# Rebalancing both layernorms, the first-layer state split and the mask build across the Pool, Activation and Vector engines

A Trainium2 kernel in raw Bass, reviewed for correctness before it was run.

## The reference

~~~python
import numpy as np
import jax
import jax.numpy as jnp
def _softmax(x, axis=-1):
    return jax.nn.softmax(x, axis=axis)
def _gelu(x):
    return jax.nn.gelu(x, approximate=True)
def _silu(x):
    return jax.nn.silu(x)
def _sigmoid(x):
    return jax.nn.sigmoid(x)
def _layernorm(x, axis=-1, eps=1e-05):
    m = jnp.mean(x, axis=axis, keepdims=True)
    v = jnp.var(x, axis=axis, keepdims=True)
    return (x - m) / jnp.sqrt(v + eps)
def _scatter_add(tgt, idx, src, axis=0):
    return tgt.at[idx].add(src)
def _segment_sum(src, seg, n):
    return jax.ops.segment_sum(src, seg, n)
kernel_name = 'mk_adj_preln_d2_adj_r2_6b0c4a'
def setup_inputs(seed: int=0):
    np.random.seed(seed)
    _w = jnp.asarray
    def _rec_inputs():
        import jax
        import jax.numpy as jnp
        _gk = jax.random.key(seed)
        x = -0.0002928 + 1 * jax.random.normal(jax.random.fold_in(_gk, 1), (16, 512, 128), jnp.float32)
        _a = jax.random.bernoulli(jax.random.fold_in(_gk, 2), 0.015625, (16, 512, 512))
        adj = _a.astype(jnp.int32)
        return (x, adj)
    x, adj = _rec_inputs()
    def _L0_gnn_setup():
        import jax, jax.numpy as jnp
        import numpy as np
        OUT = 128
        NUM_LAYERS = 3
        def _gru_cell(inp, h, w_ih, w_hh, b_ih, b_hh):
            gi = inp @ w_ih.T + b_ih
            gh = h @ w_hh.T + b_hh
            i_r, i_z, i_n = jnp.split(gi, 3, axis=-1)
            h_r, h_z, h_n = jnp.split(gh, 3, axis=-1)
            r = jax.nn.sigmoid(i_r + h_r)
            z = jax.nn.sigmoid(i_z + h_z)
            n = jnp.tanh(i_n + r * h_n)
            return (1.0 - z) * n + z * h
        key = jax.random.key(seed)
        ks = jax.random.split(key, 8)
        B, N, D = (32, 256, 128)
        x = jax.random.normal(ks[0], (B, N, D), dtype=jnp.float32)
        adj = jax.random.randint(ks[1], (B, N, N), 0, 2, dtype=jnp.int32)
        s = 1.0 / np.sqrt(OUT)
        weight = jax.random.uniform(ks[2], (NUM_LAYERS, OUT, OUT), jnp.float32, -s, s)
        w_ih = jax.random.uniform(ks[3], (3 * OUT, OUT), jnp.float32, -s, s)
        w_hh = jax.random.uniform(ks[4], (3 * OUT, OUT), jnp.float32, -s, s)
        b_ih = jax.random.uniform(ks[5], (3 * OUT,), jnp.float32, -s, s)
        b_hh = jax.random.uniform(ks[6], (3 * OUT,), jnp.float32, -s, s)
        return {'x': x, 'adj': adj, 'weight': weight, 'w_ih': w_ih, 'w_hh': w_hh, 'b_ih': b_ih, 'b_hh': b_hh}
    _L0_gnn_all = _L0_gnn_setup()
    _L0_gnn_in = {k: v for k, v in _L0_gnn_all.items() if k in ('weight', 'w_ih', 'w_hh', 'b_ih', 'b_hh')}
    del _L0_gnn_all
    def _L1_gnn_setup():
        import jax, jax.numpy as jnp
        import numpy as np
        B, S, DIN, DOUT = (8, 1024, 128, 128)
        ALPHA = 0.2
        NEG = -9000000000000000.0
        key = jax.random.key(seed)
        k1, k2, k3, k4 = jax.random.split(key, 4)
        x = jax.random.normal(k1, (B, S, DIN), dtype=jnp.float32)
        adj = jax.random.randint(k2, (B, S, S), 0, 2, dtype=jnp.int32)
        limW = float(np.sqrt(6.0 / (DIN + DOUT)))
        lima = float(np.sqrt(6.0 / (2 * DOUT + 1)))
        W = jax.random.uniform(k3, (DOUT, DIN), jnp.float32, -limW, limW)
        a = jax.random.uniform(k4, (1, 2 * DOUT), jnp.float32, -lima, lima)
        return {'x': x, 'adj': adj, 'W': W, 'a': a}
    _L1_gnn_all = _L1_gnn_setup()
    _L1_gnn_in = {k: v for k, v in _L1_gnn_all.items() if k in ('W', 'a')}
    del _L1_gnn_all
    return {'x': x, 'adj': adj, 'L0_gnn_weight': _L0_gnn_in['weight'], 'L0_gnn_w_ih': _L0_gnn_in['w_ih'], 'L0_gnn_w_hh': _L0_gnn_in['w_hh'], 'L0_gnn_b_ih': _L0_gnn_in['b_ih'], 'L0_gnn_b_hh': _L0_gnn_in['b_hh'], 'L1_gnn_W': _L1_gnn_in['W'], 'L1_gnn_a': _L1_gnn_in['a']}
def reference(x, adj, L0_gnn_weight, L0_gnn_w_ih, L0_gnn_w_hh, L0_gnn_b_ih, L0_gnn_b_hh, L1_gnn_W, L1_gnn_a):
    import jax
    import jax.numpy as jnp
    def _L0_gnn_ref(x, adj, weight, w_ih, w_hh, b_ih, b_hh):
        import jax, jax.numpy as jnp
        import numpy as np
        OUT = 128
        NUM_LAYERS = 3
        def _gru_cell(inp, h, w_ih, w_hh, b_ih, b_hh):
            gi = inp @ w_ih.T + b_ih
            gh = h @ w_hh.T + b_hh
            i_r, i_z, i_n = jnp.split(gi, 3, axis=-1)
            h_r, h_z, h_n = jnp.split(gh, 3, axis=-1)
            r = jax.nn.sigmoid(i_r + h_r)
            z = jax.nn.sigmoid(i_z + h_z)
            n = jnp.tanh(i_n + r * h_n)
            return (1.0 - z) * n + z * h
        A = (adj != 0).astype(x.dtype)
        h = x
        L = weight.shape[0]
        for i in range(L):
            m = jnp.einsum('bnd,de->bne', h, weight[i])
            aggr = jnp.einsum('bst,bsd->btd', A, m)
            h = _gru_cell(aggr, h, w_ih, w_hh, b_ih, b_hh)
        return h
    def _L1_gnn_ref(x, adj, W, a):
        import jax, jax.numpy as jnp
        import numpy as np
        B, S, DIN, DOUT = (8, 1024, 128, 128)
        ALPHA = 0.2
        NEG = -9000000000000000.0
        h = jnp.einsum('bsf,of->bso', x, W)
        a1 = a[0, :DOUT]
        a2 = a[0, DOUT:]
        f_i = h @ a1
        f_j = h @ a2
        e = f_i[:, :, None] + f_j[:, None, :]
        e = jnp.where(e >= 0, e, ALPHA * e)
        att = jnp.where(adj > 0, e, NEG)
        att = jax.nn.softmax(att, axis=2)
        h_prime = jnp.einsum('bij,bjo->bio', att, h)
        return h_prime
    h = jnp.maximum(_layernorm(x, axis=-1), 0.0)
    x = x + _L0_gnn_ref(h, adj, L0_gnn_weight, L0_gnn_w_ih, L0_gnn_w_hh, L0_gnn_b_ih, L0_gnn_b_hh)
    h = jnp.maximum(_layernorm(x, axis=-1), 0.0)
    x = x + _L1_gnn_ref(h, adj, L1_gnn_W, L1_gnn_a)
    return x
_drawn_inputs = setup_inputs
def setup_inputs(seed=0):
    import zlib
    import numpy as np
    out = dict(_drawn_inputs(seed))
    spreads = {}
    factors = {}
    for name, (base, spread) in spreads.items():
        noise = np.random.default_rng([zlib.crc32(name.encode()), seed]).standard_normal(out[name].shape)
        drawn = base * np.exp(spread * noise) if base else spread * noise
        out[name] = jnp.asarray(drawn.astype(out[name].dtype))
    for name, factor in factors.items():
        out[name] = (out[name] * factor).astype(out[name].dtype)
    return out
~~~

## The kernel before

This version passed the check below.

~~~python
from contextlib import ExitStack
import concourse.bass as bass
from concourse import mybir
F32 = mybir.dt.float32
F32R = mybir.dt.float32r
BF16 = mybir.dt.bfloat16
I32 = mybir.dt.int32
ALU = mybir.AluOpType
ACT = mybir.ActivationFunctionType
P = 128
RING = 4
EPS = 1e-5
SLOPE = 0.2
NEG = -2.0 ** 53
def graph_block(nc, x, adj, weight, w_ih, w_hh, b_ih, b_hh, W, a, out):
    B, N, D = x.shape
    C = N // P
    LAYERS = weight.shape[0]
    assert D == P and LAYERS == 3 and C == 4
    GA, GB = LAYERS, LAYERS + 1
    ITERATIONS = B + GB
    def on(i, place):
        return not isinstance(i, int) or 0 <= i - place < B
    def through(i, s):
        if isinstance(i, int):
            return sum(on(j, t) for j in range(i + 1) for t in (2, 1, 0) if j < i or t >= s)
        return i * 3 - s
    def before(i, s):
        return through(i, s) - on(i, s) if isinstance(i, int) else i * 3 - s - 1
    with ExitStack() as ctx:
        def sb(name, shape, dt=F32):
            return ctx.enter_context(nc.sbuf_tensor(name, shape, dt))
        def bank(name):
            return ctx.enter_context(nc.psum_tensor(name, [P, 512], F32))
        def sem(name):
            return ctx.enter_context(nc.semaphore(name))
        ident = sb("ident", [P, P])
        ones = sb("ones", [P, P])
        halves = sb("halves", [P, C])
        wih_in = sb("wih_in", [P, 3, D])
        whh_in = sb("whh_in", [P, 3, D])
        wl_in = sb("wl_in", [P, LAYERS, D])
        w_in = sb("w_in", [P, D])
        vec_in = sb("vec_in", [8, D])
        vecs = sb("vecs", [P, 8])
        wihT = sb("wihT", [P, 3 * D])
        wlT = sb("wlT", [P, LAYERS, D])
        whT = sb("whT", [P, 3 * D])
        whh_hi = sb("whh_hi", [P, 3 * D], F32R)
        whh_lo = sb("whh_lo", [P, 3 * D], F32R)
        wi_hi = sb("wi_hi", [P, LAYERS, 3 * D], F32R)
        wi_lo = sb("wi_lo", [P, LAYERS, 3 * D], F32R)
        wT = sb("wT", [P, D + 1])
        wa = sb("wa", [P, 2])
        wa2 = sb("wa2", [P, P])
        bsum = sb("bsum", [P, 3])
        bias = sb("bias", [P, 3])
        adj_raw = sb("adj_raw", [P, 2, C, N], I32)
        x_ring = sb("x_ring", [P, RING, C, D])
        A_ring = sb("A_ring", [P, RING, C, N], F32R)
        neg_ring = sb("neg_ring", [P, RING, C, N], BF16)
        st1 = sb("st1", [P, C, 6])
        mv1 = sb("mv1", [P, C, 2])
        ve1 = sb("ve1", [P, C])
        rstd1 = sb("rstd1", [P, C])
        xn = sb("xn", [P, C, D])
        h0 = sb("h0", [P, C, D])
        nat_hi = [sb(f"nat_hi{s}", [P, C, D], F32R) for s in range(LAYERS)]
        nat_lo = [sb(f"nat_lo{s}", [P, C, D], F32R) for s in range(LAYERS)]
        hT = [sb(f"hT{s}", [P, N]) for s in range(LAYERS + 1)]
        hT_hi = [sb(f"hT_hi{s}", [P, N], F32R) for s in range(LAYERS)]
        hT_lo = [sb(f"hT_lo{s}", [P, N], F32R) for s in range(LAYERS)]
        agg_hi = sb("agg_hi", [P, N], F32R)
        agg_lo = sb("agg_lo", [P, N], F32R)
        hnb = sb("hnb", [P, N])
        tr = sb("tr", [P, N])
        tz = sb("tz", [P, N])
        gn = sb("gn", [P, N])
        rv = sb("rv", [P, N])
        npre = sb("npre", [P, N])
        diff = sb("diff", [P, N])
        zd = sb("zd", [P, N])
        x2 = sb("x2", [P, 2, C, D])
        st2 = sb("st2", [P, C, 6])
        mv2 = sb("mv2", [P, C, 2])
        ve2 = sb("ve2", [P, C])
        rstd2 = sb("rstd2", [P, C])
        h2n = sb("h2n", [P, C, D])
        h2T = sb("h2T", [P, N])
        hp = sb("hp", [P, C, D + 1])
        g = sb("g", [P, C, N])
        gmax = sb("gmax", [P, C])
        top = sb("top", [P, C])
        ltop = sb("ltop", [P, C])
        nb1 = sb("nb1", [P, C])
        nb2 = sb("nb2", [P, C])
        e1 = sb("e1", [P, 2, N])
        e2 = sb("e2", [P, 2, N])
        prob = sb("prob", [P, C, N])
        psums = sb("psums", [P, C])
        rsum = sb("rsum", [P, C])
        probT = sb("probT", [P, 2, C, P])
        out_sb = sb("out_sb", [P, C, D])
        X, R, Z, HN, IN = (bank(n) for n in ("X", "R", "Z", "HN", "IN"))
        G0, G1, G2 = (bank(n) for n in ("G0", "G1", "G2"))
        w_loaded = sem("w_loaded")
        alone = sem("alone")
        x_loaded, adj_loaded, stored = sem("x_loaded"), sem("adj_loaded"), sem("stored")
        consts = sem("consts")
        ident_zero = sem("ident_zero")
        w_turned = sem("w_turned")
        w_copied = sem("w_copied")
        wi_made = sem("wi_made")
        wi_split_hi = sem("wi_split_hi")
        ready_w = sem("ready_w")
        mv1_done, eps1_done, rstd1_done = sem("mv1_done"), sem("eps1_done"), sem("rstd1_done")
        st1_done, xn_done, h0_done = sem("st1_done"), sem("xn_done"), sem("h0_done")
        nat0_hi, nat0_lo = sem("nat0_hi"), sem("nat0_lo")
        A_done, neg_done = sem("A_done"), sem("neg_done")
        agg_mm, hn_mm, r_mm, z_mm, in_mm = (sem(n) for n in ("agg_mm", "hn_mm", "r_mm", "z_mm", "in_mm"))
        agg_hi_done, agg_lo_done = sem("agg_hi_done"), sem("agg_lo_done")
        hnb_done, tr_done, tz_done, gn_done = (sem(n) for n in ("hnb_done", "tr_done", "tz_done", "gn_done"))
        rv_done, npre_done, diff_done = sem("rv_done"), sem("npre_done"), sem("diff_done")
        zd_done, h_done = sem("zd_done"), sem("h_done")
        hi_done = [sem(f"hi_done{s}") for s in range(LAYERS)]
        lo_done = [sem(f"lo_done{s}") for s in range(LAYERS)]
        turned = [sem(f"turned{s}") for s in range(LAYERS)]
        nat_done = [sem(f"nat_done{s}") for s in range(LAYERS)]
        hT0_done = sem("hT0_done")
        g_turned, x2_done, st2_done, mv2_done = (sem(n) for n in ("g_turned", "x2_done", "st2_done", "mv2_done"))
        eps2_done, rstd2_done, h2n_done = sem("eps2_done"), sem("rstd2_done"), sem("h2n_done")
        h2_turned, h2T_done, fj_mm, hp_mm = (sem(n) for n in ("h2_turned", "h2T_done", "fj_mm", "hp_mm"))
        hp_done, g_done, top_done, ltop_done, nb_done = (sem(n) for n in ("hp_done", "g_done", "top_done", "ltop_done", "nb_done"))
        exp_done, prob_done, prob_turned, probT_done = (sem(n) for n in ("exp_done", "prob_done", "prob_turned", "probT_done"))
        att_mm, rsum_done, out_done = sem("att_mm"), sem("rsum_done"), sem("out_done")
        def rolled(eng, body):
            for i in range(GB):
                body(i, i % RING)
            with eng.Fori(GB, B, RING) as first:
                for k in range(RING):
                    body(first + k, k)
            for i in range(B, ITERATIONS):
                body(i, i % RING)
        block = ctx.enter_context(nc.Block())
        x_v = x.rearrange("b (c p) d -> b p c d", p=P)
        adj_v = adj.rearrange("b (c p) n -> b p c n", p=P)
        out_v = out.rearrange("b (c p) d -> b p c d", p=P)
        @block.sync
        def _(sp):
            sp.sem_inc(stored, 16)
            sp.dma_start(wih_in[:], w_ih.rearrange("(g p) d -> p g d", p=P)).then_inc(w_loaded, 16)
            sp.dma_start(whh_in[:], w_hh.rearrange("(g p) d -> p g d", p=P)).then_inc(w_loaded, 16)
            sp.dma_start(wl_in[:], weight.rearrange("l p e -> p l e")).then_inc(w_loaded, 16)
            sp.dma_start(w_in[:], W).then_inc(w_loaded, 16)
            sp.dma_start(vec_in[0:3], b_ih.rearrange("(g p) -> g p", p=P)).then_inc(w_loaded, 16)
            sp.dma_start(vec_in[3:6], b_hh.rearrange("(g p) -> g p", p=P)).then_inc(w_loaded, 16)
            sp.dma_start(vec_in[6:8], a.rearrange("o (g p) -> (o g) p", p=P)).then_inc(w_loaded, 16)
            def body(i, k):
                if on(i, 0):
                    if on(i, 1):
                        sp.wait_ge(x_loaded, i * 16)
                        sp.sem_inc(alone, 1)
                    if on(i, GB):
                        sp.wait_ge(x2_done, i - GA)
                    sp.sem_inc(alone, 1)
                    sp.dma_start(x_ring[:, k], x_v[i]).then_inc(x_loaded, 16)
                    if on(i, 1):
                        sp.wait_ge(adj_loaded, i * 16)
                        sp.sem_inc(alone, 1)
                    if on(i, 2):
                        sp.wait_ge(A_done, i - 1)
                        sp.sem_inc(alone, 1)
                        sp.wait_ge(neg_done, i - 1)
                    sp.sem_inc(alone, 1)
                    sp.dma_start(adj_raw[:, k % 2], adj_v[i]).then_inc(adj_loaded, 16)
                if on(i, GB + 1):
                    sp.wait_ge(out_done, (i - GB) * C)
                    sp.sem_inc(alone, 1)
                    sp.dma_start(out_v[i - (GB + 1)], out_sb[:]).then_inc(stored, 16)
            for i in range(GB):
                body(i, i % RING)
            body(GB, 0)
            with sp.Fori(GB + 1, B - 3, RING) as first:
                for k in range(RING):
                    body(first + k, (k + 1) % RING)
            for i in range(B - 3, ITERATIONS + 1):
                body(i, i % RING)
            sp.wait_ge(stored, 16 * (B + 1))
        @block.gpsimd
        def _(pool):
            pool.memset(ident[:], 0.0).then_inc(ident_zero, 1)
            pool.memset(ones[:], 1.0)
            pool.memset(halves[:], -0.5)
            pool.wait_ge(ident_zero, 1)
            pool.affine_select(out=ident[:], in_=ident[:], compare_op=ALU.not_equal, fill=1.0, base=0,
                               pattern=[[-1, P]], channel_multiplier=1).then_inc(consts, 1)
            def body(i, k):
                if on(i, 0):
                    pool.wait_ge(mv1_done, (i + 1) * C)
                    pool.sem_inc(alone, 1)
                    pool.tensor_scalar(ve1[:], mv1[:, :, 1], EPS, None, ALU.add).then_inc(eps1_done, 1)
                    pool.wait_ge(eps1_done, i + 1)
                    pool.tensor_tensor(rstd1[:], ve1[:], halves[:], ALU.pow).then_inc(rstd1_done, 1)
                    pool.wait_ge(xn_done, (i + 1) * C)
                    pool.sem_inc(alone, 1)
                    pool.tensor_scalar(h0[:], xn[:], 0.0, None, ALU.max).then_inc(h0_done, 1)
                if on(i, 2):
                    pool.wait_ge(gn_done, through(i, 2))
                    pool.tensor_tensor(diff[:], hT[2][:], gn[:], ALU.subtract).then_inc(diff_done, 1)
                if on(i, 0):
                    pool.wait_ge(nat0_hi, i + 1)
                    pool.tensor_tensor(nat_lo[0][:], h0[:], nat_hi[0][:].bitcast(F32), ALU.subtract).then_inc(nat0_lo, 1)
                if on(i, GA):
                    pool.wait_ge(mv2_done, (i - (GA - 1)) * C)
                    pool.sem_inc(alone, 1)
                    pool.tensor_scalar(ve2[:], mv2[:, :, 1], EPS, None, ALU.add).then_inc(eps2_done, 1)
                    pool.wait_ge(eps2_done, i - (GA - 1))
                    pool.tensor_tensor(rstd2[:], ve2[:], halves[:], ALU.pow).then_inc(rstd2_done, 1)
                if on(i, 0):
                    pool.wait_ge(hi_done[0], i + 1)
                    pool.tensor_tensor(hT_lo[0][:], hT[0][:], hT_hi[0][:].bitcast(F32), ALU.subtract).then_inc(lo_done[0], 1)
                if on(i, 1):
                    pool.wait_ge(gn_done, through(i, 1))
                    pool.tensor_tensor(diff[:], hT[1][:], gn[:], ALU.subtract).then_inc(diff_done, 1)
                if on(i, 0):
                    pool.wait_ge(gn_done, through(i, 0))
                    pool.tensor_tensor(diff[:], hT[0][:], gn[:], ALU.subtract).then_inc(diff_done, 1)
                    pool.wait_ge(hi_done[1], i + 1)
                    pool.tensor_tensor(hT_lo[1][:], hT[1][:], hT_hi[1][:].bitcast(F32), ALU.subtract).then_inc(lo_done[1], 1)
            rolled(pool, body)
        @block.scalar
        def _(act):
            for l in range(LAYERS):
                act.wait_ge(wi_made, l + 1)
                act.copy(wi_hi[:, l], (G0, G1, G2)[l][:, 0:3 * D]).then_inc(wi_split_hi, 1)
            def high(i, s):
                act.wait_ge(agg_mm, through(i, s))
                act.copy(agg_hi[:], X[:]).then_inc(agg_hi_done, 1)
            def from_h(i, s):
                act.wait_ge(hn_mm, through(i, s))
                act.activation(hnb[:], HN[:], ACT.Identity, bias=bias[:, 2:3]).then_inc(hnb_done, 1)
            def gates(i, s):
                act.wait_ge(r_mm, through(i, s))
                act.activation(tr[:], R[:], ACT.Tanh, bias=bias[:, 0:1], scale=0.5).then_inc(tr_done, 1)
                act.wait_ge(z_mm, through(i, s))
                if not isinstance(i, int) or before(i, s):
                    act.wait_ge(h_done, before(i, s))
                act.activation(tz[:], Z[:], ACT.Tanh, bias=bias[:, 1:2], scale=0.5).then_inc(tz_done, 1)
            def candidate(i, s):
                act.wait_ge(npre_done, through(i, s))
                act.activation(gn[:], npre[:], ACT.Tanh, bias=vecs[:, 2:3]).then_inc(gn_done, 1)
            def natural(i, s):
                act.wait_ge(turned[s], i)
                act.copy(nat_lo[s][:], IN[:]).then_inc(nat_done[s], 1)
                act.copy(nat_hi[s][:], X[:]).then_inc(nat_done[s], 1)
            def exps(i, c):
                if c == 0:
                    act.wait_ge(nb_done, (i - (GB - 1)) * 2)
                if c >= 2:
                    act.wait_ge(prob_done, (i - GB) * C + (c - 1))
                act.activation(e1[:, c % 2], g[:, c], ACT.Exp, bias=nb1[:, c:c + 1])
                act.activation(e2[:, c % 2], g[:, c], ACT.Exp, bias=nb2[:, c:c + 1], scale=SLOPE).then_inc(exp_done, 1)
            def probT_copy(i, c):
                act.wait_ge(prob_turned, (i - GB) * C + (c + 1))
                act.copy(probT[:, c % 2], G1[:]).then_inc(probT_done, 1)
            def body(i, k):
                if on(i, 2):
                    high(i, 2)
                    from_h(i, 2)
                if on(i, 1):
                    natural(i, 1)
                if on(i, 2):
                    gates(i, 2)
                if on(i, GB):
                    exps(i, 0)
                if on(i, 2):
                    candidate(i, 2)
                if on(i, GB):
                    exps(i, 1)
                if on(i, 1):
                    high(i, 1)
                if on(i, GB):
                    exps(i, 2)
                    probT_copy(i, 0)
                if on(i, 1):
                    from_h(i, 1)
                if on(i, GB):
                    exps(i, 3)
                if on(i, 0):
                    act.wait_ge(turned[0], i + 1)
                    act.copy(hT[0][:], X[:]).then_inc(hT0_done, 1)
                if on(i, 1):
                    gates(i, 1)
                if on(i, GB):
                    probT_copy(i, 1)
                if on(i, 1):
                    candidate(i, 1)
                if on(i, 0):
                    high(i, 0)
                if on(i, GA):
                    act.wait_ge(h2_turned, i - (GA - 1))
                    act.activation(h2T[:], G0[:], ACT.Relu).then_inc(h2T_done, 1)
                if on(i, GB):
                    probT_copy(i, 2)
                if on(i, 0):
                    from_h(i, 0)
                if on(i, GB):
                    probT_copy(i, 3)
                if on(i, 1):
                    natural(i, 2)
                if on(i, 0):
                    gates(i, 0)
                    candidate(i, 0)
                if on(i, GA):
                    act.wait_ge(hp_mm, i - (GA - 1))
                    act.copy(hp[:, 0:C - 1], G1[:, 0:(C - 1) * (D + 1)])
                    act.copy(hp[:, C - 1], G2[:, 0:D + 1]).then_inc(hp_done, 1)
            rolled(act, body)
        @block.vector
        def _(dve):
            dve.wait_ge(w_turned, 1)
            dve.tensor_copy(wihT[:], R[:, 0:3 * D])
            dve.tensor_copy(wlT[:], HN[:, 0:3 * D])
            dve.tensor_copy(wT[:, 0:D], IN[:, 0:D])
            dve.tensor_copy(whT[:, 0:2 * D], Z[:, 0:2 * D])
            dve.tensor_scalar(whT[:, 2 * D:], Z[:, 2 * D:3 * D], 0.5, None, ALU.mult).then_inc(w_copied, 1)
            dve.tensor_copy(vecs[:], X[:, 0:8]).then_inc(w_copied, 1)
            dve.wait_ge(w_copied, 2)
            dve.tensor_copy(whh_hi[:], whT[:])
            dve.tensor_tensor(bsum[:], vecs[:, 0:3], vecs[:, 3:6], ALU.add)
            dve.tensor_scalar(bias[:, 2:3], vecs[:, 5:6], 0.5, None, ALU.mult).then_inc(w_copied, 1)
            dve.wait_ge(w_copied, 3)
            dve.tensor_scalar(bias[:, 0:2], bsum[:, 0:2], 0.5, None, ALU.mult)
            dve.tensor_tensor(whh_lo[:], whT[:], whh_hi[:].bitcast(F32), ALU.subtract)
            for l in range(LAYERS):
                dve.wait_ge(wi_split_hi, l + 1)
                dve.tensor_tensor(wi_lo[:, l], (G0, G1, G2)[l][:, 0:3 * D], wi_hi[:, l].bitcast(F32), ALU.subtract)
            dve.wait_ge(wi_made, LAYERS + 1)
            dve.tensor_copy(wa[:], X[:, 0:2]).then_inc(w_copied, 1)
            dve.wait_ge(w_copied, 4)
            dve.wait_ge(consts, 1)
            dve.tensor_copy(wT[:, D:D + 1], wa[:, 0:1])
            dve.tensor_scalar(wa2[:], ones[:], wa[:, 1:2], None, ALU.mult).then_inc(ready_w, 1)
            def low(i, s):
                dve.wait_ge(agg_hi_done, through(i, s))
                dve.tensor_tensor(agg_lo[:], X[:], agg_hi[:].bitcast(F32), ALU.subtract).then_inc(agg_lo_done, 1)
            def before_tanh(i, s):
                dve.wait_ge(tr_done, through(i, s))
                dve.wait_ge(hnb_done, through(i, s))
                dve.scalar_tensor_tensor(out=rv[:], in0=tr[:], scalar=1.0, in1=hnb[:], op0=ALU.add,
                                         op1=ALU.mult).then_inc(rv_done, 1)
                dve.wait_ge(rv_done, through(i, s))
                dve.wait_ge(in_mm, through(i, s))
                dve.tensor_tensor(npre[:], rv[:], IN[:], ALU.add).then_inc(npre_done, 1)
            def new_state(i, s):
                dve.wait_ge(diff_done, through(i, s))
                dve.wait_ge(tz_done, through(i, s))
                dve.scalar_tensor_tensor(out=zd[:], in0=tz[:], scalar=1.0, in1=diff[:], op0=ALU.add,
                                         op1=ALU.mult).then_inc(zd_done, 1)
                dve.wait_ge(zd_done, through(i, s))
                if s == LAYERS - 1 and on(i, GA):
                    dve.wait_ge(g_turned, i - (GA - 1))
                dve.scalar_tensor_tensor(out=hT[s + 1][:], in0=zd[:], scalar=0.5, in1=gn[:], op0=ALU.mult,
                                         op1=ALU.add).then_inc(h_done, 1)
                if s < LAYERS - 1:
                    dve.wait_ge(h_done, through(i, s))
                    dve.tensor_copy(hT_hi[s + 1][:], hT[s + 1][:]).then_inc(hi_done[s + 1], 1)
            def probabilities(i, c):
                dve.wait_ge(exp_done, (i - GB) * C + (c + 1))
                dve.scalar_tensor_tensor(out=prob[:, c], in0=e1[:, c % 2], scalar=1.0, in1=e2[:, c % 2], op0=ALU.mult,
                                         op1=ALU.max, accum_out=psums[:, c:c + 1]).then_inc(prob_done, 1)
            def body(i, k):
                if on(i, 2):
                    low(i, 2)
                if on(i, GB):
                    dve.wait_ge(fj_mm, i - (GB - 1))
                    dve.sem_inc(alone, 1)
                    for c in range(C):
                        dve.tensor_tensor_reduce(out=g[:, c], in0=G0[:], in1=neg_ring[:, k, c], scale=1.0,
                                                 scalar=-3.0e38, op0=ALU.add, op1=ALU.max,
                                                 accum_out=gmax[:, c:c + 1]).then_inc(g_done, 1)
                    dve.wait_ge(g_done, (i - (GB - 1)) * C)
                    dve.wait_ge(hp_done, i - (GB - 1))
                    dve.tensor_tensor(top[:], hp[:, :, D], gmax[:], ALU.add).then_inc(top_done, 1)
                    dve.wait_ge(top_done, i - (GB - 1))
                    dve.scalar_tensor_tensor(out=ltop[:], in0=top[:], scalar=SLOPE, in1=top[:], op0=ALU.mult,
                                             op1=ALU.max).then_inc(ltop_done, 1)
                    dve.wait_ge(ltop_done, i - (GB - 1))
                    dve.tensor_tensor(nb1[:], hp[:, :, D], ltop[:], ALU.subtract).then_inc(nb_done, 1)
                    dve.scalar_tensor_tensor(out=nb2[:], in0=hp[:, :, D], scalar=SLOPE, in1=ltop[:], op0=ALU.mult,
                                             op1=ALU.subtract).then_inc(nb_done, 1)
                if on(i, 0):
                    dve.wait_ge(x_loaded, i * 16 + 16)
                    for c in range(C):
                        dve.bn_stats(st1[:, c], x_ring[:, k, c]).then_inc(st1_done, 1)
                    for c in range(C):
                        dve.wait_ge(st1_done, i * C + (c + 1))
                        dve.sem_inc(alone, 1)
                        dve.bn_aggr(mv1[:, c], st1[:, c]).then_inc(mv1_done, 1)
                if on(i, 2):
                    before_tanh(i, 2)
                if on(i, 0):
                    dve.wait_ge(rstd1_done, i + 1)
                    for c in range(C):
                        dve.tensor_scalar(xn[:, c], x_ring[:, k, c], mv1[:, c, 0:1], rstd1[:, c:c + 1],
                                          ALU.subtract, ALU.mult).then_inc(xn_done, 1)
                if on(i, GA):
                    dve.wait_ge(g_turned, i - (GA - 1))
                    dve.tensor_tensor(x2[:, k % 2], x_ring[:, (k + 1) % RING], G0[:].rearrange("p (c d) -> p c d", c=C),
                                      ALU.add).then_inc(x2_done, 1)
                    dve.wait_ge(x2_done, i - (GA - 1))
                    for c in range(C):
                        dve.bn_stats(st2[:, c], x2[:, k % 2, c]).then_inc(st2_done, 1)
                    for c in range(C):
                        dve.wait_ge(st2_done, (i - GA) * C + (c + 1))
                        dve.sem_inc(alone, 1)
                        dve.bn_aggr(mv2[:, c], st2[:, c]).then_inc(mv2_done, 1)
                if on(i, GB):
                    probabilities(i, 0)
                if on(i, 2):
                    new_state(i, 2)
                if on(i, 0):
                    dve.wait_ge(adj_loaded, i * 16 + 16)
                    dve.tensor_scalar(A_ring[:, k], adj_raw[:, k % 2], 0.0, None,
                                      ALU.not_equal).then_inc(A_done, 1)
                    dve.tensor_scalar(neg_ring[:, k], adj_raw[:, k % 2], 0.0, NEG, ALU.is_le,
                                      ALU.mult).then_inc(neg_done, 1)
                if on(i, 1):
                    low(i, 1)
                if on(i, GB):
                    probabilities(i, 1)
                    probabilities(i, 2)
                if on(i, 0):
                    dve.wait_ge(h0_done, i + 1)
                    dve.tensor_copy(nat_hi[0][:], h0[:]).then_inc(nat0_hi, 1)
                if on(i, GA):
                    dve.wait_ge(rstd2_done, i - (GA - 1))
                    for c in range(C):
                        dve.tensor_scalar(h2n[:, c], x2[:, k % 2, c], mv2[:, c, 0:1], rstd2[:, c:c + 1],
                                          ALU.subtract, ALU.mult).then_inc(h2n_done, 1)
                if on(i, GB):
                    probabilities(i, 3)
                if on(i, 1):
                    before_tanh(i, 1)
                if on(i, 0):
                    dve.wait_ge(hT0_done, i + 1)
                    dve.tensor_copy(hT_hi[0][:], hT[0][:]).then_inc(hi_done[0], 1)
                    low(i, 0)
                if on(i, 1):
                    new_state(i, 1)
                    dve.wait_ge(hi_done[2], i)
                    dve.tensor_tensor(hT_lo[2][:], hT[2][:], hT_hi[2][:].bitcast(F32), ALU.subtract).then_inc(lo_done[2], 1)
                if on(i, 0):
                    before_tanh(i, 0)
                if on(i, GB):
                    dve.wait_ge(prob_done, (i - (GB - 1)) * C)
                    dve.reciprocal(rsum[:], psums[:]).then_inc(rsum_done, 1)
                    dve.wait_ge(rsum_done, i - (GB - 1))
                    dve.wait_ge(stored, (i - (GB - 1)) * 16)
                    dve.wait_ge(att_mm, (i - (GB - 1)) * C)
                    for c in range(C):
                        dve.scalar_tensor_tensor(out=out_sb[:, c], in0=G2[:, c * D:(c + 1) * D], scalar=rsum[:, c:c + 1],
                                                 in1=x2[:, (k + 1) % 2, c], op0=ALU.mult, op1=ALU.add).then_inc(out_done, 1)
                if on(i, 0):
                    new_state(i, 0)
            rolled(dve, body)
        @block.tensor
        def _(pe):
            pe.wait_ge(w_loaded, 16 * 7)
            pe.wait_ge(consts, 1)
            for k in range(3):
                pe.transpose(R[:, k * D:(k + 1) * D], wih_in[:, k], ident[:])
                pe.transpose(Z[:, k * D:(k + 1) * D], whh_in[:, k], ident[:])
                pe.transpose(HN[:, k * D:(k + 1) * D], wl_in[:, k], ident[:])
            pe.transpose(X[:, 0:8], vec_in[:], ident[0:8, 0:8])
            pe.transpose(IN[:, 0:D], w_in[:], ident[:]).then_inc(w_turned, 1)
            pe.wait_ge(w_copied, 2)
            for l in range(LAYERS):
                pe.matmul((G0, G1, G2)[l][:, 0:3 * D], wlT[:, l], wihT[:], start=True, stop=True).then_inc(wi_made, 1)
            pe.matmul(X[:, 0:2], w_in[:], vecs[:, 6:8], start=True, stop=True).then_inc(wi_made, 1)
            pe.wait_ge(ready_w, 1)
            def times_adjacency(i, k, s):
                if s == 0:
                    pe.wait_ge(nat0_lo, i + 1)
                    pe.wait_ge(A_done, i + 1)
                    pe.wait_ge(hT0_done, i + 1)
                else:
                    pe.wait_ge(nat_done[s], (i - (s - 1)) * 2)
                slot = (k - s) % RING
                for c in range(C):
                    for part in (nat_hi, nat_lo):
                        mm = pe.matmul(X[:], part[s][:, c], A_ring[:, slot, c], start=(c == 0 and part is nat_hi),
                                       stop=(c == C - 1 and part is nat_lo))
                mm.then_inc(agg_mm, 1)
            def three(acc, w_hi, w_lo, v_hi, v_lo, start, stop):
                pe.matmul(acc[:], w_lo, v_hi, start=start, stop=False)
                pe.matmul(acc[:], w_hi, v_lo, start=False, stop=False)
                return pe.matmul(acc[:], w_hi, v_hi, start=False, stop=stop)
            def from_state(i, s):
                pe.wait_ge(hi_done[s], i - (s - 1))
                pe.wait_ge(lo_done[s], i - (s - 1))
                for acc, k, used in ((HN, 2, hnb_done), (R, 0, tr_done), (Z, 1, tz_done)):
                    if not isinstance(i, int) or before(i, s):
                        pe.wait_ge(used, before(i, s))
                    cols = slice(k * D, (k + 1) * D)
                    mm = three(acc, whh_hi[:, cols], whh_lo[:, cols], hT_hi[s][:], hT_lo[s][:], True, acc is HN)
                    if acc is HN:
                        mm.then_inc(hn_mm, 1)
            def from_neighbours(i, s):
                pe.wait_ge(agg_lo_done, through(i, s))
                for acc, k, done in ((R, 0, r_mm), (Z, 1, z_mm), (IN, 2, in_mm)):
                    if acc is IN:
                        if not isinstance(i, int) or before(i, s):
                            pe.wait_ge(npre_done, before(i, s))
                        if s == 2 and on(i, 1):
                            pe.wait_ge(nat_done[1], i * 2 - 1)
                        if s == 0 and on(i, 1):
                            pe.wait_ge(nat_done[2], i * 2 - 1)
                    cols = slice(k * D, (k + 1) * D)
                    three(acc, wi_hi[:, s, cols], wi_lo[:, s, cols], agg_hi[:], agg_lo[:], acc is IN, True).then_inc(done, 1)
            def turn(i, s, slot):
                pe.wait_ge(hi_done[s], i)
                pe.wait_ge(lo_done[s], i)
                if not isinstance(i, int) or through(i, slot):
                    pe.wait_ge(agg_lo_done, through(i, slot))
                if not isinstance(i, int) or before(i, slot):
                    pe.wait_ge(npre_done, before(i, slot))
                for c in range(C):
                    cols = slice(c * P, (c + 1) * P)
                    pe.transpose(IN[:, cols], hT_lo[s][:, cols].bitcast(F32), ident[:])
                    mm = pe.transpose(X[:, cols], hT_hi[s][:, cols].bitcast(F32), ident[:])
                mm.then_inc(turned[s], 1)
            def turn_prob(i, c):
                if c == 0:
                    pe.wait_ge(hp_done, i - (GB - 1))
                else:
                    pe.wait_ge(probT_done, (i - GB) * C + c)
                pe.wait_ge(prob_done, (i - GB) * C + (c + 1))
                for j in range(C):
                    mm = pe.transpose(G1[:, j * P:(j + 1) * P], prob[:, c, j * P:(j + 1) * P], ident[:])
                mm.then_inc(prob_turned, 1)
            def attend(i, c):
                if c == 0:
                    pe.wait_ge(hp_done, i - (GB - 1))
                pe.wait_ge(probT_done, (i - GB) * C + (c + 1))
                for j in range(C):
                    mm = pe.matmul(G2[:, c * D:(c + 1) * D], probT[:, c % 2, j], hp[:, j, 0:D], start=(j == 0), stop=(j == C - 1))
                mm.then_inc(att_mm, 1)
            def body(i, k):
                if on(i, 2):
                    times_adjacency(i, k, 2)
                    from_state(i, 2)
                if on(i, 1):
                    turn(i, 1, 2)
                if on(i, 2):
                    from_neighbours(i, 2)
                if on(i, GA):
                    pe.wait_ge(h_done, before(i, 2) - 2 if not isinstance(i, int) else through(i - 1, 2))
                    if on(i, GB):
                        pe.wait_ge(g_done, (i - (GB - 1)) * C)
                    for c in range(C):
                        mm = pe.transpose(G0[:, c * D:(c + 1) * D], hT[LAYERS][:, c * P:(c + 1) * P], ident[:])
                    mm.then_inc(g_turned, 1)
                if on(i, 1):
                    times_adjacency(i, k, 1)
                if on(i, GB):
                    turn_prob(i, 0)
                if on(i, 1):
                    from_state(i, 1)
                if on(i, 0):
                    pe.wait_ge(h0_done, i + 1)
                    if not isinstance(i, int) or through(i, 1):
                        pe.wait_ge(agg_lo_done, through(i, 1))
                    for c in range(C):
                        mm = pe.transpose(X[:, c * P:(c + 1) * P], h0[:, c], ident[:])
                    mm.then_inc(turned[0], 1)
                if on(i, 1):
                    from_neighbours(i, 1)
                if on(i, GB):
                    attend(i, 0)
                    turn_prob(i, 1)
                if on(i, 0):
                    times_adjacency(i, k, 0)
                if on(i, GA):
                    pe.wait_ge(h2n_done, (i - (GA - 1)) * C)
                    for c in range(C):
                        mm = pe.transpose(G0[:, c * P:(c + 1) * P], h2n[:, c], ident[:])
                    mm.then_inc(h2_turned, 1)
                if on(i, GB):
                    attend(i, 1)
                    turn_prob(i, 2)
                if on(i, 0):
                    from_state(i, 0)
                if on(i, GB):
                    attend(i, 2)
                    turn_prob(i, 3)
                if on(i, 1):
                    turn(i, 2, 0)
                if on(i, 0):
                    from_neighbours(i, 0)
                if on(i, GB):
                    attend(i, 3)
                if on(i, GA):
                    pe.wait_ge(h2T_done, i - (GA - 1))
                    pe.matmul(G0[:], wa2[:], h2T[:], start=True, stop=True).then_inc(fj_mm, 1)
                    if on(i, GB):
                        pe.wait_ge(probT_done, (i - (GB - 1)) * C)
                        pe.wait_ge(out_done, (i - (GB - 1)) * C)
                    for c in range(C):
                        own = G1[:, c * (D + 1):(c + 1) * (D + 1)] if c < C - 1 else G2[:, 0:D + 1]
                        mm = pe.matmul(own, h2T[:, c * P:(c + 1) * P], wT[:], start=True, stop=True)
                    mm.then_inc(hp_mm, 1)
            rolled(pe, body)
INPUTS = ["x", "adj", "L0_gnn_weight", "L0_gnn_w_ih", "L0_gnn_w_hh", "L0_gnn_b_ih", "L0_gnn_b_hh", "L1_gnn_W", "L1_gnn_a"]
def kernel(**inputs):
    import numpy as np
    import concourse.bacc as bacc
    from concourse.bass_utils import run_bass_kernel_spmd
    nc = bacc.Bacc("TRN2", target_bir_lowering=False, num_devices=1)
    arrays, args = {}, []
    for name in INPUTS:
        v = np.ascontiguousarray(inputs[name])
        arrays[f"in_{name}"] = v
        args.append(nc.dram_tensor(f"in_{name}", v.shape, mybir.dt.from_np(v.dtype), kind="ExternalInput").ap())
    args.append(nc.dram_tensor("out_x", inputs["x"].shape, F32, kind="ExternalOutput").ap())
    graph_block(nc, *args)
    return run_bass_kernel_spmd(nc, [arrays], core_ids=[0]).results[0]["out_x"]
~~~

## The change

The change takes work off the Vector engine, which carries most of each trip. The first layernorm and its ReLU become one Activation instruction per chunk, with `rstd1` as scale and `off1 = -mean * rstd` as bias, both made on Pool. The second normalisation becomes two broadcast Pool instructions through `x2c`, and the Activation engine makes `hT_hi[0]` straight from PSUM. The two adjacency passes are moved later in the Vector stream, so that instructions on the critical path go first.

~~~diff
--- before.py
+++ after.py
@@ -62,9 +62,10 @@
         st1 = sb("st1", [P, C, 6])
         mv1 = sb("mv1", [P, C, 2])
         ve1 = sb("ve1", [P, C])
         rstd1 = sb("rstd1", [P, C])
-        xn = sb("xn", [P, C, D])
+        mr1 = sb("mr1", [P, C])
+        off1 = sb("off1", [P, C])
         h0 = sb("h0", [P, C, D])
         nat_hi = [sb(f"nat_hi{s}", [P, C, D], F32R) for s in range(LAYERS)]
         nat_lo = [sb(f"nat_lo{s}", [P, C, D], F32R) for s in range(LAYERS)]
         hT = [sb(f"hT{s}", [P, N]) for s in range(LAYERS + 1)]
@@ -84,8 +85,9 @@
         st2 = sb("st2", [P, C, 6])
         mv2 = sb("mv2", [P, C, 2])
         ve2 = sb("ve2", [P, C])
         rstd2 = sb("rstd2", [P, C])
+        x2c = sb("x2c", [P, C, D])
         h2n = sb("h2n", [P, C, D])
         h2T = sb("h2T", [P, N])
         hp = sb("hp", [P, C, D + 1])
         g = sb("g", [P, C, N])
@@ -113,9 +115,9 @@
         wi_made = sem("wi_made")
         wi_split_hi = sem("wi_split_hi")
         ready_w = sem("ready_w")
         mv1_done, eps1_done, rstd1_done = sem("mv1_done"), sem("eps1_done"), sem("rstd1_done")
-        st1_done, xn_done, h0_done = sem("st1_done"), sem("xn_done"), sem("h0_done")
+        st1_done, mr1_done, off1_done, h0_done = (sem(n) for n in ("st1_done", "mr1_done", "off1_done", "h0_done"))
         nat0_hi, nat0_lo = sem("nat0_hi"), sem("nat0_lo")
         A_done, neg_done = sem("A_done"), sem("neg_done")
         agg_mm, hn_mm, r_mm, z_mm, in_mm = (sem(n) for n in ("agg_mm", "hn_mm", "r_mm", "z_mm", "in_mm"))
         agg_hi_done, agg_lo_done = sem("agg_hi_done"), sem("agg_lo_done")
@@ -127,9 +129,9 @@
         turned = [sem(f"turned{s}") for s in range(LAYERS)]
         nat_done = [sem(f"nat_done{s}") for s in range(LAYERS)]
         hT0_done = sem("hT0_done")
         g_turned, x2_done, st2_done, mv2_done = (sem(n) for n in ("g_turned", "x2_done", "st2_done", "mv2_done"))
-        eps2_done, rstd2_done, h2n_done = sem("eps2_done"), sem("rstd2_done"), sem("h2n_done")
+        eps2_done, rstd2_done, x2c_done, h2n_done = (sem(n) for n in ("eps2_done", "rstd2_done", "x2c_done", "h2n_done"))
         h2_turned, h2T_done, fj_mm, hp_mm = (sem(n) for n in ("h2_turned", "h2T_done", "fj_mm", "hp_mm"))
         hp_done, g_done, top_done, ltop_done, nb_done = (sem(n) for n in ("hp_done", "g_done", "top_done", "ltop_done", "nb_done"))
         exp_done, prob_done, prob_turned, probT_done = (sem(n) for n in ("exp_done", "prob_done", "prob_turned", "probT_done"))
         att_mm, rsum_done, out_done = sem("att_mm"), sem("rsum_done"), sem("out_done")
@@ -200,11 +202,13 @@
                     pool.sem_inc(alone, 1)
                     pool.tensor_scalar(ve1[:], mv1[:, :, 1], EPS, None, ALU.add).then_inc(eps1_done, 1)
                     pool.wait_ge(eps1_done, i + 1)
                     pool.tensor_tensor(rstd1[:], ve1[:], halves[:], ALU.pow).then_inc(rstd1_done, 1)
-                    pool.wait_ge(xn_done, (i + 1) * C)
+                    pool.wait_ge(rstd1_done, i + 1)
+                    pool.tensor_tensor(mr1[:], mv1[:, :, 0], rstd1[:], ALU.mult).then_inc(mr1_done, 1)
+                    pool.wait_ge(mr1_done, i + 1)
                     pool.sem_inc(alone, 1)
-                    pool.tensor_scalar(h0[:], xn[:], 0.0, None, ALU.max).then_inc(h0_done, 1)
+                    pool.tensor_scalar(off1[:], mr1[:], -1.0, None, ALU.mult).then_inc(off1_done, 1)
                 if on(i, 2):
                     pool.wait_ge(gn_done, through(i, 2))
                     pool.tensor_tensor(diff[:], hT[2][:], gn[:], ALU.subtract).then_inc(diff_done, 1)
                 if on(i, 0):
@@ -215,10 +219,16 @@
                     pool.sem_inc(alone, 1)
                     pool.tensor_scalar(ve2[:], mv2[:, :, 1], EPS, None, ALU.add).then_inc(eps2_done, 1)
                     pool.wait_ge(eps2_done, i - (GA - 1))
                     pool.tensor_tensor(rstd2[:], ve2[:], halves[:], ALU.pow).then_inc(rstd2_done, 1)
-                if on(i, 0):
-                    pool.wait_ge(hi_done[0], i + 1)
+                    pool.tensor_tensor(x2c[:], x2[:, k % 2], mv2[:, :, 0:1].broadcast_to([P, C, D]),
+                                       ALU.subtract).then_inc(x2c_done, 1)
+                    pool.wait_ge(rstd2_done, i - (GA - 1))
+                    pool.wait_ge(x2c_done, i - (GA - 1))
+                    pool.tensor_tensor(h2n[:], x2c[:], rstd2[:].rearrange("p (c o) -> p c o", o=1).broadcast_to([P, C, D]),
+                                       ALU.mult).then_inc(h2n_done, 1)
+                if on(i, 0):
+                    pool.wait_ge(hT0_done, i + 1)
                     pool.tensor_tensor(hT_lo[0][:], hT[0][:], hT_hi[0][:].bitcast(F32), ALU.subtract).then_inc(lo_done[0], 1)
                 if on(i, 1):
                     pool.wait_ge(gn_done, through(i, 1))
                     pool.tensor_tensor(diff[:], hT[1][:], gn[:], ALU.subtract).then_inc(diff_done, 1)
@@ -272,8 +282,13 @@
                 if on(i, 2):
                     gates(i, 2)
                 if on(i, GB):
                     exps(i, 0)
+                if on(i, 0):
+                    act.wait_ge(off1_done, i + 1)
+                    for c in range(C):
+                        act.activation(h0[:, c], x_ring[:, k, c], ACT.Relu, bias=off1[:, c:c + 1],
+                                       scale=rstd1[:, c:c + 1]).then_inc(h0_done, 1)
                 if on(i, 2):
                     candidate(i, 2)
                 if on(i, GB):
                     exps(i, 1)
@@ -287,8 +302,9 @@
                 if on(i, GB):
                     exps(i, 3)
                 if on(i, 0):
                     act.wait_ge(turned[0], i + 1)
+                    act.copy(hT_hi[0][:], X[:]).then_inc(hi_done[0], 1)
                     act.copy(hT[0][:], X[:]).then_inc(hT0_done, 1)
                 if on(i, 1):
                     gates(i, 1)
                 if on(i, GB):
@@ -398,13 +414,8 @@
                         dve.sem_inc(alone, 1)
                         dve.bn_aggr(mv1[:, c], st1[:, c]).then_inc(mv1_done, 1)
                 if on(i, 2):
                     before_tanh(i, 2)
-                if on(i, 0):
-                    dve.wait_ge(rstd1_done, i + 1)
-                    for c in range(C):
-                        dve.tensor_scalar(xn[:, c], x_ring[:, k, c], mv1[:, c, 0:1], rstd1[:, c:c + 1],
-                                          ALU.subtract, ALU.mult).then_inc(xn_done, 1)
                 if on(i, GA):
                     dve.wait_ge(g_turned, i - (GA - 1))
                     dve.tensor_tensor(x2[:, k % 2], x_ring[:, (k + 1) % RING], G0[:].rearrange("p (c d) -> p c d", c=C),
                                       ALU.add).then_inc(x2_done, 1)
@@ -418,40 +429,34 @@
                 if on(i, GB):
                     probabilities(i, 0)
                 if on(i, 2):
                     new_state(i, 2)
+                if on(i, 1):
+                    low(i, 1)
+                if on(i, GB):
+                    probabilities(i, 1)
                 if on(i, 0):
                     dve.wait_ge(adj_loaded, i * 16 + 16)
                     dve.tensor_scalar(A_ring[:, k], adj_raw[:, k % 2], 0.0, None,
                                       ALU.not_equal).then_inc(A_done, 1)
-                    dve.tensor_scalar(neg_ring[:, k], adj_raw[:, k % 2], 0.0, NEG, ALU.is_le,
-                                      ALU.mult).then_inc(neg_done, 1)
-                if on(i, 1):
-                    low(i, 1)
-                if on(i, GB):
-                    probabilities(i, 1)
+                if on(i, GB):
                     probabilities(i, 2)
                 if on(i, 0):
-                    dve.wait_ge(h0_done, i + 1)
+                    dve.wait_ge(h0_done, (i + 1) * C)
                     dve.tensor_copy(nat_hi[0][:], h0[:]).then_inc(nat0_hi, 1)
-                if on(i, GA):
-                    dve.wait_ge(rstd2_done, i - (GA - 1))
-                    for c in range(C):
-                        dve.tensor_scalar(h2n[:, c], x2[:, k % 2, c], mv2[:, c, 0:1], rstd2[:, c:c + 1],
-                                          ALU.subtract, ALU.mult).then_inc(h2n_done, 1)
                 if on(i, GB):
                     probabilities(i, 3)
                 if on(i, 1):
                     before_tanh(i, 1)
                 if on(i, 0):
-                    dve.wait_ge(hT0_done, i + 1)
-                    dve.tensor_copy(hT_hi[0][:], hT[0][:]).then_inc(hi_done[0], 1)
                     low(i, 0)
                 if on(i, 1):
                     new_state(i, 1)
                     dve.wait_ge(hi_done[2], i)
                     dve.tensor_tensor(hT_lo[2][:], hT[2][:], hT_hi[2][:].bitcast(F32), ALU.subtract).then_inc(lo_done[2], 1)
                 if on(i, 0):
+                    dve.tensor_scalar(neg_ring[:, k], adj_raw[:, k % 2], 0.0, NEG, ALU.is_le,
+                                      ALU.mult).then_inc(neg_done, 1)
                     before_tanh(i, 0)
                 if on(i, GB):
                     dve.wait_ge(prob_done, (i - (GB - 1)) * C)
                     dve.reciprocal(rsum[:], psums[:]).then_inc(rsum_done, 1)
@@ -567,9 +572,9 @@
                     turn_prob(i, 0)
                 if on(i, 1):
                     from_state(i, 1)
                 if on(i, 0):
-                    pe.wait_ge(h0_done, i + 1)
+                    pe.wait_ge(h0_done, (i + 1) * C)
                     if not isinstance(i, int) or through(i, 1):
                         pe.wait_ge(agg_lo_done, through(i, 1))
                     for c in range(C):
                         mm = pe.transpose(X[:, c * P:(c + 1) * P], h0[:, c], ident[:])
@@ -581,9 +586,9 @@
                     turn_prob(i, 1)
                 if on(i, 0):
                     times_adjacency(i, k, 0)
                 if on(i, GA):
-                    pe.wait_ge(h2n_done, (i - (GA - 1)) * C)
+                    pe.wait_ge(h2n_done, i - (GA - 1))
                     for c in range(C):
                         mm = pe.transpose(G0[:, c * P:(c + 1) * P], h2n[:, c], ident[:])
                     mm.then_inc(h2_turned, 1)
                 if on(i, GB):
~~~

## The check

The check is the build for the chip, then a run in the instruction-level simulator with its race detector on. The run must end, and the outputs must be finite and agree with the reference within bounds. The ways it can end:

A. it passes
B. a data race: two accesses to the same memory (SBUF, PSUM or DRAM) that nothing orders, a PSUM bank conflict among them
C. a semaphore race: a wait that different increments can meet, or an increment or clear that is not ordered with a wait and can change what the wait sees
D. deadlock or hang: instructions wait on each other for ever, whether the build finds the cycle, the simulator stops, or the run times out
E. NaN or inf turns up in an output or on the way
F. wrong values: finite, but they differ from the reference by more than the check allows
G. a read of memory that was never written or still holds another tile's data, or an access out of bounds
H. the build refuses the kernel: no space, an operand or instruction that the hardware rules do not allow, or a check of the builder such as low-precision accumulation
I. the chip stops the program with an error

## The review, before the run

**`h0`, `rstd1`, `off1`.**
- Pool writes `rstd1`, waits `rstd1_done`, makes `mr1`, waits `mr1_done`, then makes `off1`. Activation waits `off1_done, i + 1`, which covers both operands. It also covers `x_ring`, because `off1` follows `mv1_done`, which follows Vector's `x_loaded` wait.
- Overwrite on the next trip: Pool waits `nat0_hi, i + 1`, and Vector gives that only after `h0_done, (i + 1) * C`. The activations of trip i have therefore ended before `rstd1` or `off1` changes.
- `mv1` is now read by Pool for the mean too. Vector's next `bn_aggr` follows its own `h0_done` wait, which follows `mr1_done`.
- Rewriting `h0` needs its three readers finished. The PE transposes end before `turned[0]`, which Activation awaited. The Vector copy ends before `nat0_hi`, awaited by Pool ahead of the next `off1`. Pool's `nat_lo[0]` ends before `agg_mm`, awaited in `high(i, 0)`.

**Counts.** `h0_done` now rises by four per trip, and both waiters use `(i + 1) * C`. `h2n_done` now rises by one, and PE waits `i - (GA - 1)`: 1 in body 3, 16 in body 18. `hi_done[0]` still rises once per graph, now from Activation only. No wait on `xn_done` remains.

**`x_ring`.** The load for graph i waits `x2_done, i - GA`, which is the `x2` of graph i-4 in body i-1. Vector had already awaited that graph's `h0_done` in body i-4, so the new Activation reader is covered.

**`hT_hi[0]` and bank X.** Activation copies X twice and signals `hT0_done` on the second copy. PE waits for that before `times_adjacency(i, k, 0)` overwrites X. Pool waits only on `hT0_done`, but the `hT_hi[0]` copy precedes it on the same in-order engine; `hp_done` and `exp_done` already rely on this. The next write of `hT_hi[0]` follows `turned[0]` of the next trip, which PE issues after `from_state(i, 0)`. The F32R output from PSUM has the same form as `agg_hi`.

**Second layernorm on Pool.** `mv2_done` orders `x2` and `mv2` before `x2c`. `h2n` waits both `rstd2_done` and `x2c_done`. The chain `h2n_done`, `h2_turned`, `h2T_done`, `fj_mm` returns to Vector at the top of body i+1. That is before `mv2` is rewritten in body i+1 and before the same half of `x2` is rewritten in body i+2. The same chain protects `h2n`, `x2c` and `rstd2`. Index `k % 2` matches the Vector writer. PE's write of `h2n` into G0 still follows Vector's `x2` read, through `mv2_done` and Pool.

**Moved mask work.** `neg_ring[:, k]` is read near the top of the body for graph i-4 and written later for graph i, as before. SP waits both `A_done` and `neg_done` at `i - 1` before reusing `adj_raw`. `A_ring`'s slot was last used by PE in body i-2.

**Deadlock.** Activation's new wait needs Pool's first block, which needs `bn_aggr`, which needs only the x load of graph i, `high(i, 2)` and previous-trip results. `candidate(i, 2)` comes later in both streams. Pool's second-norm block sits behind `nat0_hi`, which needs `exps(i, 2)` and `high(i, 1)`. Neither waits on `h2n`. `low(i, 0)` needs `nat0_lo`, `A_done` and `hT0_done`, all issued earlier. The tail bodies 16 to 19 keep matching `on` conditions.

**Space and numerics.** `x2c` replaces `xn` at 2 KiB, and the two small tensors add 32 bytes per partition to about 192 KiB. The Trainium skill's "SBUF — State Buffer" page gives about 208 KiB usable. There are roughly 76 semaphores. `x * rstd - mean * rstd` has no harmful cancellation for inputs near N(0, 1). The skill's "ScalarE: Activation LUTs" page allows per-partition pointers for both scale and bias.

**Least trust.** The two `broadcast_to([P, C, D])` operands on Pool are a form not used before in this kernel. Their shapes agree and they are step-0 reads, so a builder refusal is the main remaining risk. The new Pool `tensor_scalar` keeps the separating `sem_inc(alone, 1)` that its neighbours use.

Chances: A 86%, B 4%, C 1%, D 2%, E 1%, F 2%, G 1%, H 3%, I 0%.

Forecast: A

## The result

The version passed the check.

## Which parts matter

Each of these was run through the same check:

- the change without its part at lines 219 to 276 (from `if on(i, 0):`) of the kernel before: deadlocked ("DeadlockException: Deadlock detected! / simulate(): machine quiescent with 32 timeline(s) still parked — deadlock: /   core 0 I-1282: parked on SemWait { wait: SyncWait { sync_type: semaphore, id: 118, ant_name: Some("h0_done"), wait_mode: sem_ge_imm, wait_value: Some(4), wait_reg: None }, receive_overhead_ns: 7 }")
- the change without its part at lines 426 to 447 (from `dve.tensor_scalar(neg_ring[:, k], adj_raw[:, k % 2], 0.0, NEG, ALU.is_`) of the kernel before: failed with a data race ("RaceCondition: Single-core race (core 0) / READ(h0) without proper synchronization with prior op WRITE(h0) which is Activation instruction #5, but this READ is only synchronized with Activation instructions through #4. / Prior Instruction I-638 : ACT Activation out=[dt.float32@h0_set+128:[[512, 128], [1, 128]]] in=[dt.float32@x_ring_set+128:[[2048, 128], [1, 128]], dt.float32@off1_set+1:[[4, 128], [1, 1]], dt.float32@rstd1_set+1:[[4, 128], [1, 1]], 0] func=ActivationFunctionType.Relu  update:S[h0_done]++1")

## Why

The version passed, so the evidence supports the ordering of the whole kernel. Two runs with a part left out show what the handover of `h0` rests on.

**`h0`: producer moved from Pool to Activation.**
- Activation now writes `h0` in four instructions, each with `.then_inc(h0_done, 1)`. Vector and PE both wait `h0_done, (i + 1) * C`. In trip 0 that is 4, which means all four chunks.
- One left-out run removed the group at lines 219 to 276, which holds the `act.activation(h0[:, c], ...)` loop. Pool's old write of `h0` stayed deleted, so no instruction raised `h0_done`.
- In that build PE's `h0_done` wait is its first wait in body 0. Vector's comes after `bn_aggr` and the `A_ring` pass. Activation's first wait in body 0 is `turned[0]`, and PE issues that only after its own `h0_done` wait.
- The tool reports a wait on `h0_done` with value 4 that nothing could meet. It does not say whether the printed waiter is PE or Vector. Both have that value in trip 0.
- The other left-out run restored Vector's old wait, `dve.wait_ge(h0_done, i + 1)`. The result was a race on `h0`.
- The prior write is at `h0_set+128` with `off1_set+1`, which is chunk 1. It reads `x_ring_set+128`, which is slot 0.
- The count fits trip 0. Activation runs three `wi_hi` copies, then chunk 0 as instruction 4 and chunk 1 as instruction 5. A wait for 1 covers Activation through instruction 4 and nothing later. PE's wait was already `(i + 1) * C` there, so the under-waiting reader is Vector's `nat_hi[0]` copy.

**`rstd1` and `off1`.** Pool makes `off1` after `mr1_done`, and `mr1` after `rstd1_done`, so `off1_done` covers both operands of the activation. Before the next trip Pool passes `pool.wait_ge(nat0_hi, i + 1)`. Vector gives that only after `h0_done, (i + 1) * C`, so the operands are not rewritten early. Taking that wait below `(i + 1) * C` would weaken this link as well, though Pool's `hT0_done` wait in the same body, reached through PE's own `h0_done` wait, would still order the rewrite; that effect is not run on its own.

**`hT_hi[0]`.** Activation copies it from X first and `hT[0]` second. Pool waits only on `hT0_done`, raised by the second copy, and this covers both. The detector's wording, "through #4", shows that it counts an engine's instructions in order. Swapping the two copies would leave Pool's read of `hT_hi[0]` uncovered; not run.

**`h2n`.** Four Vector increments became one Pool increment, and PE's wait fell to `i - (GA - 1)`. Keeping the factor `C` would ask for 4 in body 3, where one increment exists; not run. G0 is safe because `h2n` follows `mv2_done`, which follows Vector's `x2` read of G0.

**Masks.** SP still waits both `A_done` and `neg_done` before refilling `adj_raw`, so the later `neg_ring` pass cannot lose its input.

**Not settled.** Each left-out part bundles several edits, and each run shows only its first failure. The restored Vector part would also raise `hi_done[0]` twice and `h2n_done` five times per graph; no run reached a verdict on that. The new Pool broadcasts and the new order of the Vector passes were never removed alone.

## On a chip

The kernel relies on a later increment from the same engine covering earlier writes, as with `hT0_done` and the `hT_hi[0]` copy. The Trainium skill's "PSUM — Partial Sum Buffer" page says an engine-attached update fires when its own instruction completes, and nothing shown measures on a chip that an earlier Activation write to SBUF has landed by then. Whether moving work to Pool saves time is also open, since no timing is shown.

## The review in hindsight

The forecast was right. The deciding step was the count check: "`h0_done` now rises by four per trip, and both waiters use `(i + 1) * C`." The race run confirms that the old `i + 1` is too low on Vector, since it leaves the read of chunk 1 unordered with its write; PE's value was not varied.

The step "Vector gives that only after `h0_done, (i + 1) * C`" was also sound, because it uses the same count to protect `rstd1` and `off1` against the next trip. The deadlock paragraph placed Activation's new wait against Pool and Vector in stream order, and the pass bears that out.

The place named for least trust, the two `broadcast_to([P, C, D])` operands, built and gave values within the bounds. The caution was reasonable, since that form was new to the kernel. What the left-out runs show to be sensitive was elsewhere, at the producer and the wait value of `h0`.

No real flaw shows. The claim that a later Activation increment covers an earlier copy was supported by pointing at `hp_done` and `exp_done`, which the passing earlier kernel already used in that way.

## What to carry to other kernels

When a producer moves to another engine, or is split into several instructions, find every waiter on its semaphore and recompute the value from the new number of increments per trip. A wait left at one per trip on a four-part write is a race on the second part, as the run on `h0` shows. Check too which instructions raise the semaphore after the move, because with the old producer removed and the new one absent its waits cannot be met, and with both present the counts no longer name one producer's progress. Then check that the same wait still protects the operands that the new producer reads.
